# Second pair's layer-norm scaling moved from the GpSimd engine to the Scalar engine, with a new shift term from the Vector engine and per-pair semaphores

A Trainium2 kernel in raw Bass, reviewed for correctness before it was run.

## The reference

~~~python
import numpy as np
import jax
import jax.numpy as jnp
def _softmax(x, axis=-1):
    return jax.nn.softmax(x, axis=axis)
def _gelu(x):
    return jax.nn.gelu(x, approximate=True)
def _silu(x):
    return jax.nn.silu(x)
def _sigmoid(x):
    return jax.nn.sigmoid(x)
def _layernorm(x, axis=-1, eps=1e-05):
    m = jnp.mean(x, axis=axis, keepdims=True)
    v = jnp.var(x, axis=axis, keepdims=True)
    return (x - m) / jnp.sqrt(v + eps)
def _scatter_add(tgt, idx, src, axis=0):
    return tgt.at[idx].add(src)
def _segment_sum(src, seg, n):
    return jax.ops.segment_sum(src, seg, n)
kernel_name = 'mk_conv_seq_d2_conv_nchw256_r4_c5ac1e'
def setup_inputs(seed: int=0):
    np.random.seed(seed)
    _w = jnp.asarray
    def _rec_inputs():
        import jax
        import jax.numpy as jnp
        _gk = jax.random.key(seed)
        x = -0.0002928 + 1 * jax.random.normal(jax.random.fold_in(_gk, 1), (4, 64, 16, 16), jnp.float32)
        return x
    x = _rec_inputs()
    def _L0_conv_setup():
        import jax, jax.numpy as jnp
        import numpy as np
        GROUPS = 8
        EPS = 1e-05
        def group_norm(x, gamma, beta):
            B, C, H, W = x.shape
            xr = x.reshape(B, GROUPS, C // GROUPS, H * W)
            mu = xr.mean(axis=(2, 3), keepdims=True)
            var = xr.var(axis=(2, 3), keepdims=True)
            xn = (xr - mu) * jax.lax.rsqrt(var + EPS)
            xn = xn.reshape(B, C, H * W)
            return xn * gamma[None, :, None] + beta[None, :, None]
        key = jax.random.key(seed)
        k1, k2, k3 = jax.random.split(key, 3)
        B, C, H, W = (4, 64, 16, 16)
        x = jax.random.normal(k1, (B, C, H, W), dtype=jnp.float32)
        gamma = jnp.ones((C,), dtype=jnp.float32)
        beta = jnp.zeros((C,), dtype=jnp.float32)
        w_qkv = jax.random.normal(k2, (3 * C, C), dtype=jnp.float32) * C ** (-0.5)
        w_proj = jax.random.normal(k3, (C, C), dtype=jnp.float32) * C ** (-0.5)
        b_proj = jnp.zeros((C,), dtype=jnp.float32)
        return {'x': x, 'gamma': gamma, 'beta': beta, 'w_qkv': w_qkv, 'w_proj': w_proj, 'b_proj': b_proj}
    _L0_conv_all = _L0_conv_setup()
    _L0_conv_in = {k: v for k, v in _L0_conv_all.items() if k in ('gamma', 'beta', 'w_qkv', 'w_proj', 'b_proj')}
    del _L0_conv_all
    def _L1_conv_setup():
        import jax, jax.numpy as jnp
        import numpy as np
        D_MODEL = 64
        D_STATE = 32
        D_CONV = 4
        HEADDIM = 16
        NHEADS = D_MODEL // HEADDIM
        D_INNER = D_MODEL
        CONV_DIM = D_INNER + 2 * D_STATE
        D_IN_PROJ = 2 * D_INNER + 2 * D_STATE + NHEADS
        EPS = 1e-05
        def _mamba2_core(u, in_w, conv_w, conv_b, dt_bias, A_log, Dp, rms_w, out_w):
            b, L, _ = u.shape
            zxbcdt = jnp.einsum('bld,ed->ble', u, in_w)
            z = zxbcdt[..., :D_INNER]
            xBC = zxbcdt[..., D_INNER:D_INNER + CONV_DIM]
            dt = jax.nn.softplus(zxbcdt[..., -NHEADS:] + dt_bias)
            xc = jax.lax.conv_general_dilated(xBC.transpose(0, 2, 1), conv_w[:, None, :], (1,), [(D_CONV - 1, 0)], dimension_numbers=('NCH', 'OIH', 'NCH'), feature_group_count=CONV_DIM)
            xBC = jax.nn.silu((xc + conv_b[None, :, None]).transpose(0, 2, 1))
            xs = xBC[..., :D_INNER].reshape(b, L, NHEADS, HEADDIM)
            Bm = xBC[..., D_INNER:D_INNER + D_STATE]
            Cm = xBC[..., D_INNER + D_STATE:]
            A = -jnp.exp(A_log)
            def step(state, inp):
                dt_t, x_t, B_t, C_t = inp
                dA = jnp.exp(dt_t * A)
                state = state * dA[:, :, None, None] + (dt_t[:, :, None] * x_t)[..., None] * B_t[:, None, None, :]
                y_t = jnp.einsum('bhpn,bn->bhp', state, C_t)
                return (state, y_t)
            state0 = jnp.zeros((b, NHEADS, HEADDIM, D_STATE), u.dtype)
            _, ys = jax.lax.scan(step, state0, (dt.transpose(1, 0, 2), xs.transpose(1, 0, 2, 3), Bm.transpose(1, 0, 2), Cm.transpose(1, 0, 2)))
            y = ys.transpose(1, 0, 2, 3) + Dp[None, None, :, None] * xs
            y = y.reshape(b, L, D_INNER)
            y = y * jax.nn.silu(z)
            y = y * jax.lax.rsqrt(jnp.mean(y * y, axis=-1, keepdims=True) + EPS) * rms_w
            return jnp.einsum('bld,ed->ble', y, out_w)
        key = jax.random.key(seed)
        ks = jax.random.split(key, 12)
        b, h, w = (4, 32, 32)
        x = jax.random.normal(ks[0], (b, D_MODEL, h, w), jnp.float32)
        s = 0.02
        params = {'norm_g': jnp.ones((D_MODEL,), jnp.float32), 'norm_b': jnp.zeros((D_MODEL,), jnp.float32), 'in_w': jax.random.normal(ks[1], (D_IN_PROJ, D_MODEL), jnp.float32) * s, 'conv_w': jax.random.normal(ks[2], (CONV_DIM, D_CONV), jnp.float32) * 0.1, 'conv_b': jnp.zeros((CONV_DIM,), jnp.float32), 'dt_bias': jax.random.normal(ks[3], (NHEADS,), jnp.float32) * 0.1, 'A_log': jnp.log(jax.random.uniform(ks[4], (NHEADS,), jnp.float32, 1.0, 16.0)), 'Dp': jnp.ones((NHEADS,), jnp.float32), 'rms_w': jnp.ones((D_INNER,), jnp.float32), 'out_w': jax.random.normal(ks[5], (D_MODEL, D_INNER), jnp.float32) * s, 'se1_w': jax.random.normal(ks[6], (D_MODEL // 4, D_MODEL), jnp.float32) * s, 'se1_b': jnp.zeros((D_MODEL // 4,), jnp.float32), 'se2_w': jax.random.normal(ks[7], (D_MODEL, D_MODEL // 4), jnp.float32) * s, 'se2_b': jnp.zeros((D_MODEL,), jnp.float32)}
        return {'x': x, **params}
    _L1_conv_all = _L1_conv_setup()
    _L1_conv_in = {k: v for k, v in _L1_conv_all.items() if k in ('norm_g', 'norm_b', 'in_w', 'conv_w', 'conv_b', 'dt_bias', 'A_log', 'Dp', 'rms_w', 'out_w', 'se1_w', 'se1_b', 'se2_w', 'se2_b')}
    del _L1_conv_all
    return {'x': x, 'L0_conv_gamma': _L0_conv_in['gamma'], 'L0_conv_beta': _L0_conv_in['beta'], 'L0_conv_w_qkv': _L0_conv_in['w_qkv'], 'L0_conv_w_proj': _L0_conv_in['w_proj'], 'L0_conv_b_proj': _L0_conv_in['b_proj'], 'L1_conv_norm_g': _L1_conv_in['norm_g'], 'L1_conv_norm_b': _L1_conv_in['norm_b'], 'L1_conv_in_w': _L1_conv_in['in_w'], 'L1_conv_conv_w': _L1_conv_in['conv_w'], 'L1_conv_conv_b': _L1_conv_in['conv_b'], 'L1_conv_dt_bias': _L1_conv_in['dt_bias'], 'L1_conv_A_log': _L1_conv_in['A_log'], 'L1_conv_Dp': _L1_conv_in['Dp'], 'L1_conv_rms_w': _L1_conv_in['rms_w'], 'L1_conv_out_w': _L1_conv_in['out_w'], 'L1_conv_se1_w': _L1_conv_in['se1_w'], 'L1_conv_se1_b': _L1_conv_in['se1_b'], 'L1_conv_se2_w': _L1_conv_in['se2_w'], 'L1_conv_se2_b': _L1_conv_in['se2_b']}
def reference(x, L0_conv_gamma, L0_conv_beta, L0_conv_w_qkv, L0_conv_w_proj, L0_conv_b_proj, L1_conv_norm_g, L1_conv_norm_b, L1_conv_in_w, L1_conv_conv_w, L1_conv_conv_b, L1_conv_dt_bias, L1_conv_A_log, L1_conv_Dp, L1_conv_rms_w, L1_conv_out_w, L1_conv_se1_w, L1_conv_se1_b, L1_conv_se2_w, L1_conv_se2_b):
    import jax
    import jax.numpy as jnp
    def _L0_conv_ref(x, gamma, beta, w_qkv, w_proj, b_proj):
        import jax, jax.numpy as jnp
        import numpy as np
        GROUPS = 8
        EPS = 1e-05
        def group_norm(x, gamma, beta):
            B, C, H, W = x.shape
            xr = x.reshape(B, GROUPS, C // GROUPS, H * W)
            mu = xr.mean(axis=(2, 3), keepdims=True)
            var = xr.var(axis=(2, 3), keepdims=True)
            xn = (xr - mu) * jax.lax.rsqrt(var + EPS)
            xn = xn.reshape(B, C, H * W)
            return xn * gamma[None, :, None] + beta[None, :, None]
        B, C, H, W = x.shape
        N = H * W
        xn = group_norm(x, gamma, beta)
        qkv = jnp.einsum('oc,bcn->bon', w_qkv, xn)
        q, k, v = jnp.split(qkv, 3, axis=1)
        scores = jnp.einsum('bcn,bcm->bnm', q, k) * C ** (-0.5)
        attn = jax.nn.softmax(scores, axis=-1)
        out = jnp.einsum('bcm,bnm->bcn', v, attn)
        y = jnp.einsum('oc,bcn->bon', w_proj, out) + b_proj[None, :, None]
        return x + y.reshape(B, C, H, W)
    def _L1_conv_ref(x, norm_g, norm_b, in_w, conv_w, conv_b, dt_bias, A_log, Dp, rms_w, out_w, se1_w, se1_b, se2_w, se2_b):
        import jax, jax.numpy as jnp
        import numpy as np
        D_MODEL = 64
        D_STATE = 32
        D_CONV = 4
        HEADDIM = 16
        NHEADS = D_MODEL // HEADDIM
        D_INNER = D_MODEL
        CONV_DIM = D_INNER + 2 * D_STATE
        D_IN_PROJ = 2 * D_INNER + 2 * D_STATE + NHEADS
        EPS = 1e-05
        def _mamba2_core(u, in_w, conv_w, conv_b, dt_bias, A_log, Dp, rms_w, out_w):
            b, L, _ = u.shape
            zxbcdt = jnp.einsum('bld,ed->ble', u, in_w)
            z = zxbcdt[..., :D_INNER]
            xBC = zxbcdt[..., D_INNER:D_INNER + CONV_DIM]
            dt = jax.nn.softplus(zxbcdt[..., -NHEADS:] + dt_bias)
            xc = jax.lax.conv_general_dilated(xBC.transpose(0, 2, 1), conv_w[:, None, :], (1,), [(D_CONV - 1, 0)], dimension_numbers=('NCH', 'OIH', 'NCH'), feature_group_count=CONV_DIM)
            xBC = jax.nn.silu((xc + conv_b[None, :, None]).transpose(0, 2, 1))
            xs = xBC[..., :D_INNER].reshape(b, L, NHEADS, HEADDIM)
            Bm = xBC[..., D_INNER:D_INNER + D_STATE]
            Cm = xBC[..., D_INNER + D_STATE:]
            A = -jnp.exp(A_log)
            def step(state, inp):
                dt_t, x_t, B_t, C_t = inp
                dA = jnp.exp(dt_t * A)
                state = state * dA[:, :, None, None] + (dt_t[:, :, None] * x_t)[..., None] * B_t[:, None, None, :]
                y_t = jnp.einsum('bhpn,bn->bhp', state, C_t)
                return (state, y_t)
            state0 = jnp.zeros((b, NHEADS, HEADDIM, D_STATE), u.dtype)
            _, ys = jax.lax.scan(step, state0, (dt.transpose(1, 0, 2), xs.transpose(1, 0, 2, 3), Bm.transpose(1, 0, 2), Cm.transpose(1, 0, 2)))
            y = ys.transpose(1, 0, 2, 3) + Dp[None, None, :, None] * xs
            y = y.reshape(b, L, D_INNER)
            y = y * jax.nn.silu(z)
            y = y * jax.lax.rsqrt(jnp.mean(y * y, axis=-1, keepdims=True) + EPS) * rms_w
            return jnp.einsum('bld,ed->ble', y, out_w)
        b, c, h, w = x.shape
        L = h * w
        u = x.transpose(0, 2, 3, 1).reshape(b, L, c)
        mu = jnp.mean(u, axis=-1, keepdims=True)
        var = jnp.mean((u - mu) ** 2, axis=-1, keepdims=True)
        u = (u - mu) * jax.lax.rsqrt(var + EPS) * norm_g + norm_b
        out = _mamba2_core(u, in_w, conv_w, conv_b, dt_bias, A_log, Dp, rms_w, out_w)
        out_img = out.reshape(b, h, w, c).transpose(0, 3, 1, 2)
        pooled = jnp.mean(out_img, axis=(2, 3))
        hdn = jax.nn.relu(pooled @ se1_w.T + se1_b)
        attn = jax.nn.sigmoid(hdn @ se2_w.T + se2_b)
        return x + out_img * attn[:, :, None, None]
    def _gn(v, G=32, eps=1e-05):
        B_, C_, H_, W_ = v.shape
        g = v.reshape(B_, G, C_ // G, H_, W_)
        m = jnp.mean(g, axis=(2, 3, 4), keepdims=True)
        s = jnp.var(g, axis=(2, 3, 4), keepdims=True)
        return ((g - m) / jnp.sqrt(s + eps)).reshape(v.shape)
    def _ln_c(v, eps=1e-06):
        m = jnp.mean(v, axis=1, keepdims=True)
        s = jnp.var(v, axis=1, keepdims=True)
        return (v - m) / jnp.sqrt(s + eps)
    def _ln_t(v, eps=1e-05):
        m = jnp.mean(v, axis=-1, keepdims=True)
        s = jnp.var(v, axis=-1, keepdims=True)
        return (v - m) / jnp.sqrt(s + eps)
    def _to_tokens(v):
        B_, C_, H_, W_ = v.shape
        return v.reshape(B_, C_, H_ * W_).transpose(0, 2, 1)
    def _from_tokens(t, like):
        B_, C_, H_, W_ = like.shape
        return t.transpose(0, 2, 1).reshape(B_, C_, H_, W_)
    x = _L0_conv_ref(x, L0_conv_gamma, L0_conv_beta, L0_conv_w_qkv, L0_conv_w_proj, L0_conv_b_proj)
    x = _L1_conv_ref(x, L1_conv_norm_g, L1_conv_norm_b, L1_conv_in_w, L1_conv_conv_w, L1_conv_conv_b, L1_conv_dt_bias, L1_conv_A_log, L1_conv_Dp, L1_conv_rms_w, L1_conv_out_w, L1_conv_se1_w, L1_conv_se1_b, L1_conv_se2_w, L1_conv_se2_b)
    return x
_drawn_inputs = setup_inputs
def setup_inputs(seed=0):
    import zlib
    import numpy as np
    out = dict(_drawn_inputs(seed))
    spreads = {'L0_conv_gamma': (1.0, 0.2),
     'L0_conv_beta': (0.0, 0.1),
     'L0_conv_b_proj': (0.0, 0.1),
     'L1_conv_norm_g': (1.0, 0.6),
     'L1_conv_norm_b': (0.0, 0.8),
     'L1_conv_conv_b': (0.0, 0.1),
     'L1_conv_Dp': (1.0, 0.6),
     'L1_conv_rms_w': (1.0, 0.6),
     'L1_conv_se1_b': (0.0, 2.0),
     'L1_conv_se2_b': (0.0, 0.8)}
    factors = {'L1_conv_dt_bias': 64.0,
     'L1_conv_A_log': 8.0,
     'L1_conv_se1_w': 64.0,
     'L1_conv_se2_w': 24.942}
    for name, (base, spread) in spreads.items():
        noise = np.random.default_rng([zlib.crc32(name.encode()), seed]).standard_normal(out[name].shape)
        drawn = base * np.exp(spread * noise) if base else spread * noise
        out[name] = jnp.asarray(drawn.astype(out[name].dtype))
    for name, factor in factors.items():
        out[name] = (out[name] * factor).astype(out[name].dtype)
    return out
~~~

## The kernel before

This version passed the check below.

Parts that the change does not touch are left out, as marked.

~~~python
import concourse.bass as bass
from concourse import mybir
from contextlib import ExitStack
import math
B, C, N = 4, 64, 256
BP = 2
PAIRS = B // BP
T = 128
NT = N // T
K = NT * BP
GROUP = C // 8
NH, HD, DS = 4, 16, 32
TAPS = 4
HID = C // 4
OC = C + HID
LEAD = TAPS - 1
UP = N + LEAD
EPS = 1e-5
SOFTPLUS = 11
WARM = {
    ("start", 0): 3584,
    ("group", 0): 2048,
}
E_GAMMA, E_BETA, E_QP, E_KV, E_BPROJ = 0, 1, 2, 66, 194
E_COLS = 258
L_NG, L_NB, L_RMS, L_D, L_CONVB, L_SE2B, L_SE1B = 0, 1, 2, 3, 4, 6, 7
L_DTB, L_ALOG, L_INW, L_WZ, L_WDT = 12, 16, 20, 148, 276
L_OUTW, L_OUTWT, L_SE1T, L_SE2T = 284, 412, 476, 492
L_PICK, L_TAPS = 620, 622
L_COLS = 1134
# ... lines 31 to 39 left out
def attention_mamba_kernel(nc: bass.Bass, x: bass.AP, early: bass.AP, late: bass.AP, out: bass.AP):
    fp32 = mybir.dt.float32
    ALU = mybir.AluOpType
    ACT = mybir.ActivationFunctionType
    AX = mybir.AxisListType
    ART = artanh_coefficients(4)
    x_v = x.rearrange("(p b) c h w -> p (b c) (h w)", b=BP)
    out_v = out.rearrange("(p b) c h w -> p (b c) (h w)", b=BP)
    ctx = ExitStack()
    with ctx:
        def sb(name, shape):
            return ctx.enter_context(nc.sbuf_tensor(name, shape, fp32))
        busy = ctx.enter_context(nc.sbuf_tensor("busy", [128, 512], mybir.dt.bfloat16))
        def sem(name):
            return ctx.enter_context(nc.semaphore(name))
        xc = sb("xc", [128, PAIRS, N])
        pe_ = sb("params_early", [128, E_COLS])
        pl = sb("params_late", [128, L_COLS])
        ident = sb("ident", [128, 128])
        group_mean = sb("group_mean", [128, 128])
        after = sb("after", [128, 128])
        upto = sb("upto", [128, 128])
        minus_half = sb("minus_half", [128, 4])
        mix = sb("mix", [128, 2, 128])
        conv_w = sb("conv_w", [128, TAPS, 128])
        outw = sb("outw", [128, BP, OC])
        ones = sb("ones", [128, 1])
        neg_a = sb("neg_a", [128, NH])
        half_bias = sb("half_bias", [128, 3])
        rms_gain = sb("rms_gain", [128, 1])
        gst = sb("gst", [128, PAIRS, 6])
        gmv = sb("gmv", [128, PAIRS, 2])
        gsq = sb("gsq", [128, PAIRS])
        gin = sb("gin", [128, 3, PAIRS])
        gve = sb("gve", [128, PAIRS])
        grs = sb("grs", [128, PAIRS])
        xg = sb("xg", [128, PAIRS, N])
        xn = sb("xn", [128, PAIRS, N])
        keys = sb("keys", [128, PAIRS, N])
        vals = sb("vals", [128, PAIRS, K, C + 1])
        xT = sb("xT", [128, PAIRS, K, C])
        neg_max = sb("neg_max", [128, PAIRS, BP, NT])
        prob = sb("prob", [128, PAIRS, BP, NT, N])
        probT = sb("probT", [128, PAIRS, BP, NT, N])
        rden = sb("rden", [128, PAIRS, BP, NT])
        h = sb("h", [128, PAIRS, K, C])
        hT = sb("hT", [128, PAIRS, N])
        lst = sb("lst", [128, PAIRS, K, 6])
        lmv = sb("lmv", [128, PAIRS, K, 2])
        lve = sb("lve", [128, PAIRS, BP, NT])
        lrs = sb("lrs", [128, PAIRS, BP, NT])
        u = sb("u", [128, PAIRS, NT, BP, C])
        uc = sb("uc", [128, PAIRS, UP])
        half_t = sb("half_t", [128, PAIRS, BP, N])
        s = sb("s", [128, PAIRS, BP, N])
        cs = sb("cs", [128, PAIRS, N])
        zt = sb("zt", [128, PAIRS, N])
        zg = sb("zg", [128, PAIRS, N])
        dx = sb("dx", [128, PAIRS, K, NH])
        dn = sb("dn", [128, PAIRS * K * NH])
        de = sb("de", [128, PAIRS * K * NH])
        dd = sb("dd", [128, PAIRS * K * NH])
        dr = sb("dr", [128, PAIRS * K * NH])
        dz = sb("dz", [128, PAIRS * K * NH])
        dw = sb("dw", [128, PAIRS * K * NH])
        dq = sb("dq", [128, 2, PAIRS * K * NH])
        dt = sb("dt", [128, PAIRS, K, NH])
        a = sb("a", [128, PAIRS, K, NH])
        am = sb("am", [128, PAIRS, K, NH, T])
        decay = sb("decay", [128, PAIRS, K, NH, T])
        gm = sb("gm", [128, PAIRS, K, T])
        att = sb("att", [128, PAIRS, K, NH, T])
        dtx = sb("dtx", [128, PAIRS, K * NH // 2, 4, HD])
        bT = sb("bT", [128, PAIRS, BP, DS])
        wdtx = sb("wdtx", [128, PAIRS, BP, C])
# ... lines 115 to 130 left out
        bank = [ctx.enter_context(nc.psum_tensor(f"bank{i}", [128, 512], fp32)) for i in range(8)]
# ... lines 132 to 147 left out
        ps_sT = bank[6]
        ps_G = [bank[7], bank[3]]
        ps_S = [bank[1], bank[2]]
        ps_ys = [bank[5], bank[4]]
        ps_mid = bank[6]
        ps_o = [bank[5], bank[4]]
        ps_out = bank[7]
        ps_se = bank[0]
        s_x = [sem(f"s_x{p}") for p in range(PAIRS)]
        s_early, s_late, s_out = sem("s_early"), sem("s_late"), sem("s_out")
        s_zero, s_ident, s_group, s_masks = sem("s_zero"), sem("s_ident"), sem("s_group"), sem("s_masks")
        s_mixkp, s_mixvp, s_mixk, s_mixv = sem("s_mixkp"), sem("s_mixvp"), sem("s_mixk"), sem("s_mixv")
        s_gst, s_gmv, s_gsq, s_gin = sem("s_gst"), sem("s_gmv"), sem("s_gsq"), sem("s_gin")
        s_gg, s_gve, s_grs = sem("s_gg"), sem("s_gve"), sem("s_grs")
        s_xg, s_xn0, s_xn1 = sem("s_xg"), sem("s_xn0"), sem("s_xn1")
        s_busy, s_pad = sem("s_busy"), sem("s_pad")
        s_xTp, s_xT = sem("s_xTp"), sem("s_xT")
        s_keysp, s_valsp, s_vals = sem("s_keysp"), sem("s_valsp"), sem("s_vals")
        s_keys = [sem(f"s_keys{p}") for p in range(PAIRS)]
        s_score, s_max, s_prob, s_probTp = sem("s_score"), sem("s_max"), sem("s_prob"), sem("s_probTp")
        s_probT = sem("s_probT")
        s_y, s_h, s_hTp, s_hT = sem("s_y"), sem("s_h"), sem("s_hTp"), sem("s_hT")
        s_lve, s_lrs, s_u, s_uTp = sem("s_lve"), sem("s_lrs"), sem("s_u"), sem("s_uTp")
        s_uc = sem("s_uc")
        s_wconv, s_outwp, s_outw = sem("s_wconv"), sem("s_outwp"), sem("s_outw")
        s_nega, s_half, s_Gc = sem("s_nega"), sem("s_half"), sem("s_Gc")
        s_conv = [sem(f"s_conv{w}") for w in range(2)]
        s_half_t, s_half_v, s_ycx = sem("s_half_t"), sem("s_half_v"), sem("s_ycx")
        s_s, s_cs = sem("s_s"), sem("s_cs")
        s_dtp, s_zp, s_zt, s_zg, s_dx = sem("s_dtp"), sem("s_zp"), sem("s_zt"), sem("s_zg"), sem("s_dx")
        s_dn, s_de, s_softplus = sem("s_dn"), sem("s_de"), sem("s_softplus")
        s_am, s_S, s_decay = sem("s_am"), sem("s_S"), sem("s_decay")
        s_sT, s_dtx, s_bT, s_G, s_gm, s_att = (sem("s_sT"), sem("s_dtx"), sem("s_bT"), sem("s_G"),
                                               sem("s_gm"), sem("s_att"))
        s_wdtx, s_statep, s_state, s_awide, s_carry = (sem("s_wdtx"), sem("s_statep"), sem("s_state"),
                                                       sem("s_awide"), sem("s_carry"))
        s_inter, s_ys, s_yc, s_y2, s_ysq = sem("s_inter"), sem("s_ys"), sem("s_yc"), sem("s_y2"), sem("s_ysq")
        s_ysum = sem("s_ysum")
        s_o, s_yve, s_yrs = sem("s_o"), sem("s_yve"), sem("s_yrs")
        s_q3, s_o3, s_outp = sem("s_q3"), sem("s_o3"), sem("s_outp")
        s_hidp, s_hid, s_gatep, s_gatet = sem("s_hidp"), sem("s_hid"), sem("s_gatep"), sem("s_gatet")
        s_res = sem("s_res")
        s_vec, s_act = sem("s_vec"), sem("s_act")
        s_bn = sem("s_bn")
        block = ctx.enter_context(nc.Block())
        @block.sync
        def _(sync):
# ... lines 195 to 199 left out
            sync.wait_ge(s_out, 16 * PAIRS)
        @block.gpsimd
        def _(pool):
            nc.gpsimd.memset(group_mean[:, :], 1.0 / GROUP).then_inc(s_zero, 1)
            nc.gpsimd.memset(ident[:, :], 0.0).then_inc(s_zero, 1)
            nc.gpsimd.memset(minus_half[:, :], -0.5).then_inc(s_zero, 1)
            nc.gpsimd.memset(mix[:, :, :], 0.0).then_inc(s_zero, 1)
            pool.wait_ge(s_zero, 4)
            gv = group_mean[:, :].rearrange("c (g j) -> c g j", j=GROUP)
            gpat = [[-GROUP, 128 // GROUP], [0, GROUP]]
            nc.gpsimd.affine_select(out=gv, in_=gv, compare_op=ALU.is_ge, fill=0.0, base=0, pattern=gpat,
                                    channel_multiplier=1).then_inc(s_group, 1)
            pool.wait_ge(s_group, 1)
            nc.gpsimd.affine_select(out=gv, in_=gv, compare_op=ALU.is_ge, fill=0.0, base=GROUP - 1,
                                    pattern=[[GROUP, 128 // GROUP], [0, GROUP]],
                                    channel_multiplier=-1).then_inc(s_group, 1)
            nc.gpsimd.affine_select(out=ident[:, :], in_=ident[:, :], compare_op=ALU.not_equal, fill=1.0,
                                    base=0, pattern=[[-1, 128]], channel_multiplier=1).then_inc(s_ident, 1)
            pool.wait_ge(s_gve, PAIRS)
            nc.gpsimd.tensor_tensor(grs[:, :], gve[:, :], minus_half[:, 0:PAIRS], ALU.pow).then_inc(s_grs, 1)
            pool.wait_ge(s_xn0, 1)
            nc.gpsimd.memset(vals[:, :, :, C:C + 1], 1.0).then_inc(s_zero, 1)
            nc.gpsimd.memset(after[:, :], 1.0).then_inc(s_zero, 1)
            nc.gpsimd.memset(upto[:, :], 1.0).then_inc(s_zero, 1)
            nc.gpsimd.memset(uc[:, :, 0:LEAD], 0.0).then_inc(s_zero, 1)
            pool.wait_ge(s_zero, 8)
            nc.gpsimd.affine_select(out=after[:, :], in_=after[:, :], compare_op=ALU.is_gt, fill=0.0, base=0,
                                    pattern=[[-1, 128]], channel_multiplier=1).then_inc(s_masks, 1)
            nc.gpsimd.affine_select(out=upto[:, :], in_=upto[:, :], compare_op=ALU.is_ge, fill=0.0, base=0,
                                    pattern=[[1, 128]], channel_multiplier=-1).then_inc(s_masks, 1)
            pool.wait_ge(s_late, 16)
            nc.gpsimd.tensor_tensor(
                conv_w[:, :, :], pl[:, L_INW:L_INW + 128].unsqueeze(1).to_broadcast([128, TAPS, 128]),
                pl[:, L_TAPS:L_TAPS + TAPS * 128].rearrange("p (k c) -> p k c", k=TAPS), ALU.mult).then_inc(s_wconv, 1)
            nc.gpsimd.memset(cs[:, :, T:N], 0.0).then_inc(s_pad, 1)
            nc.gpsimd.memset(state[:, :, :, :], 0.0).then_inc(s_pad, 1)
            nc.gpsimd.memset(ones[:, :], 1.0).then_inc(s_pad, 1)
            nc.gpsimd.memset(outw[:, :, :], 0.0).then_inc(s_pad, 1)
            nc.gpsimd.memset(dtx[:, :, :, :, :], 0.0).then_inc(s_pad, 1)
            def layer_rstd(p, b):
                pool.wait_ge(s_lve, BP * p + b + 1)
                nc.gpsimd.tensor_tensor(lrs[:, p, b, :], lve[:, p, b, :], minus_half[:, 0:NT], ALU.pow)\
                    .then_inc(s_lrs, 1)
            def layer_scale(p, b):
                pool.wait_ge(s_lrs, BP * p + b + 1)
                for i in range(NT):
                    k = BP * i + b
                    nc.gpsimd.tensor_scalar(u[:, p, i, b, :], h[:, p, k, :], lmv[:, p, k, 0:1],
                                            lrs[:, p, b, i:i + 1], ALU.subtract, ALU.mult).then_inc(s_u, 1)
            def masked_decay(p, k):
                pool.wait_ge(s_softplus, SOFTPLUS)
                nc.gpsimd.affine_select(
                    out=am[:, p, k, :, :], in_=a[:, p, k, :].unsqueeze(2).to_broadcast([128, NH, T]),
                    compare_op=ALU.is_ge, fill=0.0, base=0, pattern=[[0, NH], [1, T]],
                    channel_multiplier=-1).then_inc(s_am, 1)
            def mask_products(p):
                pool.wait_ge(s_Gc, BP * (p + 1))
                nc.gpsimd.affine_select(out=gm[:, p, :, :], in_=gm[:, p, :, :], compare_op=ALU.is_ge, fill=0.0, base=0,
                                        pattern=[[0, K], [1, T]], channel_multiplier=-1).then_inc(s_gm, 1)
            def wide_decay(p):
                pool.wait_ge(s_softplus, SOFTPLUS)
                nc.gpsimd.tensor_copy(a_wide[:, p, :, :, :],
                                      a[:, p, BP:K, :].unsqueeze(3).to_broadcast([128, BP, NH, HD]))\
                    .then_inc(s_awide, 1)
            def rms_rstd(p, i):
                pool.wait_ge(s_yve, NT * p + i + 1)
                nc.gpsimd.tensor_tensor(yrs[:, p, BP * i:BP * i + BP], yve[:, p, BP * i:BP * i + BP],
                                        minus_half[:, 0:BP], ALU.pow).then_inc(s_yrs, 1)
            layer_rstd(0, 0)
            layer_rstd(0, 1)
            layer_rstd(1, 0)
            layer_scale(1, 0)
            layer_rstd(1, 1)
            layer_scale(1, 1)
            masked_decay(0, 0)
            masked_decay(0, 1)
            masked_decay(0, 2)
            mask_products(0)
            masked_decay(0, 3)
            masked_decay(1, 0)
            masked_decay(1, 1)
            wide_decay(0)
            masked_decay(1, 2)
            wide_decay(1)
            masked_decay(1, 3)
            mask_products(1)
            rms_rstd(0, 0)
            rms_rstd(0, 1)
            rms_rstd(1, 0)
            rms_rstd(1, 1)
        @block.scalar
        def _(act):
            done = [0]
            def link(ins):
                done[0] += 1
                ins.then_inc(s_act, 1)
# ... lines 296 to 315 left out
            def group_norm(p):
                act.wait_ge(s_grs, 1)
                act.wait_ge(s_xg, PAIRS)
                nc.scalar.activation(xn[:, p, :], xg[:, p, :], ACT.Identity, scale=grs[:, p:p + 1],
                                     bias=pe_[:, E_BETA:E_BETA + 1]).then_inc(s_xn1, 1)
            def keys_copy(p):
                act.wait_ge(s_keysp, p + 1)
                nc.scalar.activation(keys[:, p, :], ps_keys[p][:, 0:N], ACT.Copy, scale=C ** -0.5)\
                    .then_inc(s_keys[p], 1)
            def values_copy(p):
                act.wait_ge(s_valsp, p + 1)
                nc.scalar.activation(vals[:, p, :, 0:C],
                                     ps_vals[p][:, 0:N].rearrange("p (k c) -> p k c", k=K), ACT.Copy)\
                    .then_inc(s_vals, 1)
            def softmax(p, b):
                act.wait_ge(s_max, BP * p + b + 1)
                for i in range(NT):
                    nc.scalar.activation(prob[:, p, b, i, :], ps_score[p][b][:, N * i:N * i + N], ACT.Exp,
                                         bias=neg_max[:, p, b, i:i + 1]).then_inc(s_prob, 1)
            def probT_copy(p, b):
                act.wait_ge(s_probTp, BP * p + b + 1)
                nc.scalar.activation(probT[:, p, b, :, :].rearrange("p i n -> p (i n)"), ps_probT[b][:, :],
                                     ACT.Copy).then_inc(s_probT, 1)
            def h_copy():
                act.wait_ge(s_hTp, 1)
                nc.scalar.activation(hT[:, :, :].rearrange("p q n -> p (q n)"), ps_hT[:, :], ACT.Copy).then_inc(s_hT, 1)
            def weights():
                act.wait_ge(s_half, 2)
                act.wait_ge(s_pad, 4)
                act.wait_ge(s_outwp, 1)
                for b in range(BP):
                    rows = slice(C * b, C * b + C)
                    nc.scalar.activation(outw[rows, b, 0:C], pl[rows, L_OUTWT:L_OUTWT + C], ACT.Identity,
                                         scale=rms_gain[rows, :]).then_inc(s_outw, 1)
                    nc.scalar.activation(outw[rows, b, C:OC], ps_excited[rows, 0:HID], ACT.Identity,
                                         scale=rms_gain[rows, :]).then_inc(s_outw, 1)
            def layer_affine(p):
                if p == 0:
                    act.wait_ge(s_zero, 7)
                act.wait_ge(s_uTp, p + 1)
                nc.scalar.activation(uc[:, p, LEAD:LEAD + N], ps_uT[:, 0:N], ACT.Identity,
                                     scale=pl[:, L_NG:L_NG + 1], bias=pl[:, L_NB:L_NB + 1]).then_inc(s_uc, 1)
            def gate_tanh(p):
                act.wait_ge(s_zp, p + 1)
                nc.scalar.activation(zt[:, p, :], ps_z[:, N:2 * N], ACT.Tanh, scale=0.5).then_inc(s_zt, 1)
            def conv_tanh(p, w):
                act.wait_ge(s_half, 2)
                act.wait_ge(s_conv[w], BP * (p + 1))
                nc.scalar.activation(half_t[:, p, w, :], ps_conv[p][w][:, 0:N], ACT.Tanh, scale=0.5,
                                     bias=half_bias[:, w:w + 1]).then_inc(s_half_t, 1)
                act.wait_ge(s_half_t, 2 * p + w + 1)
                nc.scalar.activation(ps_conv[p][w][:, 0:N], ps_conv[p][w][:, 0:N], ACT.Identity, scale=0.5,
                                     bias=half_bias[:, w:w + 1]).then_inc(s_half_v, 1)
            def c_copy(p):
                if p == 0:
                    act.wait_ge(s_pad, 1)
                act.wait_ge(s_s, 2 * p + 2)
                for b in range(BP):
                    at = bc_rows(b)
# ... lines 375 to 389 left out
            def chunk_state(p):
                if p == 0:
                    act.wait_ge(s_pad, 2)
                act.wait_ge(s_statep, p + 1)
                for b in range(BP):
# ... lines 395 to 402 left out
            def squeeze(p):
                act.wait_ge(s_hidp, p + 1)
                nc.scalar.activation(hidden[:, p, :], ps_se[0:BP * HID, 0:BP], ACT.Relu, scale=2.0 / N,
                                     bias=pl[0:BP * HID, L_SE1B:L_SE1B + 1]).then_inc(s_hid, 1)
            def excite(p):
                act.wait_ge(s_gatep, p + 1)
                nc.scalar.activation(gate_t[:, p:p + 1], ps_se[:, BP:BP + 1], ACT.Tanh, scale=0.5,
                                     bias=half_bias[:, 2:3]).then_inc(s_gatet, 1)
            mix_keys()
            mix_values()
            group_norm(1)
            keys_copy(0)
            late_constants()
            values_copy(0)
            softmax(0, 0)
            softmax(0, 1)
            probT_copy(0, 0)
            softmax(1, 0)
            probT_copy(0, 1)
            probT_copy(1, 0)
            softmax(1, 1)
            probT_copy(1, 1)
            layer_affine(0)
            conv_tanh(0, 0)
            layer_affine(1)
            conv_tanh(0, 1)
            dt_exp()
            c_copy(0)
            gate_tanh(0)
            products_copy(0)
            weights()
            h_copy()
            conv_tanh(1, 0)
            decays(0, 0)
            gate_tanh(1)
            decays(0, 1)
            conv_tanh(1, 1)
            decays(0, 2)
            decays(0, 3)
            chunk_state(0)
            c_copy(1)
            square(0, 0)
            products_copy(1)
            decays(1, 0)
            square(0, 1)
            decays(1, 1)
# ... lines 449 to 458 left out
        def _(dve):
# ... lines 460 to 471 left out
            dve.wait_ge(s_gmv, PAIRS)
            nc.vector.tensor_tensor(gsq[:, :], gmv[:, :, 0], gmv[:, :, 0], ALU.mult).then_inc(s_gsq, 1)
            nc.vector.tensor_copy(gin[:, 0, :], gmv[:, :, 0]).then_inc(s_gin, 1)
            nc.vector.tensor_scalar(gin[:, 1, :], gmv[:, :, 0], -1.0, None, ALU.mult).then_inc(s_gin, 1)
            dve.wait_ge(s_gsq, 1)
            nc.vector.scalar_tensor_tensor(gin[:, 2, :], gmv[:, :, 1], EPS, gsq[:, :], ALU.add, ALU.add)\
                .then_inc(s_gin, 1)
            dve.wait_ge(s_gg, 1)
            for p in range(PAIRS):
                nc.vector.tensor_scalar(gve[:, p:p + 1], ps_group[:, p:p + 1], ps_group[:, PAIRS + p:PAIRS + p + 1],
                                        ps_group[:, 2 * PAIRS + p:2 * PAIRS + p + 1], ALU.mult, ALU.add)\
                    .then_inc(s_gve, 1)
            dve.wait_ge(s_early, 16)
            for p in range(PAIRS):
                nc.vector.tensor_scalar(xg[:, p, :], xc[:, p, :], ps_group[:, p:p + 1],
                                        pe_[:, E_GAMMA:E_GAMMA + 1], ALU.subtract, ALU.mult).then_inc(s_xg, 1)
            dve.wait_ge(s_grs, 1)
            dve.wait_ge(s_xg, 1)
            nc.vector.tensor_scalar(xn[:, 0, :], xg[:, 0, :], grs[:, 0:1], pe_[:, E_BETA:E_BETA + 1],
                                    ALU.mult, ALU.add).then_inc(s_xn0, 1)
            def tokens(p):
                dve.wait_ge(s_xTp, PAIRS)
# ... lines 494 to 497 left out
            def keys_copy(p):
                dve.wait_ge(s_keysp, p + 1)
                nc.vector.tensor_scalar(keys[:, p, :], ps_keys[p][:, 0:N], C ** -0.5, None,
                                        ALU.mult).then_inc(s_keys[p], 1)
            def values_copy(p):
                dve.wait_ge(s_valsp, p + 1)
# ... lines 504 to 509 left out
            def residual(p, b):
                dve.wait_ge(s_y, BP * p + b + 1)
                yv = ps_y[b][:, 0:NT * (C + 1)].rearrange("p (i c) -> p i c", i=NT)
                link(nc.vector.reciprocal(rden[:, p, b, :], yv[:, :, C]))
                dve.wait_ge(s_xT, PAIRS)
                for i in range(NT):
                    k = BP * i + b
                    nc.vector.scalar_tensor_tensor(h[:, p, k, :], yv[:, i, 0:C], rden[:, p, b, i:i + 1],
                                                   xT[:, p, k, :], ALU.mult, ALU.add).then_inc(s_h, 1)
            def layer_stats(p, b):
                done_h, done_bn = NT * (BP * p + b), 2 * NT * (BP * p + b)
                for i in range(NT):
                    dve.wait_ge(s_h, done_h + i + 1)
                    nc.vector.bn_stats(lst[:, p, BP * i + b, :], h[:, p, BP * i + b, :]).then_inc(s_bn, 1)
                for i in range(NT):
                    dve.wait_ge(s_bn, done_bn + i + 1)
                    nc.vector.bn_aggr(lmv[:, p, BP * i + b, :], lst[:, p, BP * i + b, :]).then_inc(s_bn, 1)
                dve.wait_ge(s_bn, done_bn + 2 * NT)
                nc.vector.tensor_scalar(lve[:, p, b, :], lmv[:, p, b:K:BP, 1], EPS, None, ALU.add)\
                    .then_inc(s_lve, 1)
            def layer_scale(p, b):
                dve.wait_ge(s_lrs, BP * p + b + 1)
                for i in range(NT):
                    k = BP * i + b
                    nc.vector.tensor_scalar(u[:, p, i, b, :], h[:, p, k, :], lmv[:, p, k, 0:1],
                                            lrs[:, p, b, i:i + 1], ALU.subtract, ALU.mult).then_inc(s_u, 1)
            def dt_argument():
                dve.wait_ge(s_dtp, PAIRS)
                nc.vector.tensor_tensor(dx[:, :, :, :].rearrange("p q k h -> p (q k) h"),
                                        ps_dt[:, 0:PAIRS * K * NH].rearrange("p (k h) -> p k h", h=NH),
                                        pl[:, L_DTB:L_DTB + NH].unsqueeze(1).to_broadcast([128, PAIRS * K, NH]),
                                        ALU.add).then_inc(s_dx, 1)
            def dt_magnitude():
                dve.wait_ge(s_dx, 1)
                dxf = dx[:, :, :, :].rearrange("p q k h -> p (q k h)")
                nc.vector.scalar_tensor_tensor(dn[:, :], dxf, -1.0, dxf, ALU.mult, ALU.min)\
                    .then_inc(s_dn, 1)
            def softplus(step):
                e, d, r, z, w = de[:, :], dd[:, :], dr[:, :], dz[:, :], dw[:, :]
                q = [dq[:, 0, :], dq[:, 1, :]]
                if step == 0:
                    dve.wait_ge(s_de, 1)
                else:
                    dve.wait_ge(s_softplus, step)
                if step == 0:
                    ins = nc.vector.tensor_scalar(d, e, 2.0, None, ALU.add)
                elif step == 1:
                    ins = nc.vector.reciprocal(r, d)
                elif step == 2:
                    ins = nc.vector.tensor_tensor(z, e, r, ALU.mult)
                elif step == 3:
                    ins = nc.vector.tensor_tensor(w, z, z, ALU.mult)
                elif step == 4:
                    ins = nc.vector.tensor_scalar(q[0], w, ART[4], None, ALU.mult)
                elif step < 8:
                    ins = nc.vector.scalar_tensor_tensor(q[step % 2 == 1], q[step % 2 == 0], ART[8 - step], w,
                                                         ALU.add, ALU.mult)
                elif step == 8:
                    ins = nc.vector.scalar_tensor_tensor(q[0], q[1], ART[0], z, ALU.add, ALU.mult)
                elif step == 9:
                    ins = nc.vector.scalar_tensor_tensor(dt[:, :, :, :].rearrange("p q k h -> p (q k h)"),
                                                         dx[:, :, :, :].rearrange("p q k h -> p (q k h)"), 0.0, q[0],
                                                         ALU.max, ALU.add)
                else:
                    dve.wait_ge(s_nega, 1)
                    ins = nc.vector.tensor_tensor(a[:, :, :, :].rearrange("p q k h -> p (q k) h"),
                                                  dt[:, :, :, :].rearrange("p q k h -> p (q k) h"),
                                                  neg_a[:, :].unsqueeze(1).to_broadcast([128, PAIRS * K, NH]), ALU.mult)
                ins.then_inc(s_softplus, 1)
            def conv_silu(p, w):
                dve.wait_ge(s_half_v, 2 * p + w + 1)
                nc.vector.scalar_tensor_tensor(s[:, p, w, :], half_t[:, p, w, :], 1.0, ps_conv[p][w][:, 0:N],
                                               ALU.add, ALU.mult).then_inc(s_s, 1)
            def gate_silu(p):
                dve.wait_ge(s_zt, p + 1)
                nc.vector.scalar_tensor_tensor(zg[:, p, :], zt[:, p, :], 1.0, ps_z[:, N:2 * N],
                                               ALU.add, ALU.mult).then_inc(s_zg, 1)
            def token_inputs(p):
                dve.wait_ge(s_sT, p + 1)
                dve.wait_ge(s_softplus, 10)
                if p == 0:
                    dve.wait_ge(s_pad, 5)
                nc.vector.tensor_tensor(
                    dtx[:, p, :, 0:4:3, :], ps_sT[:, 0:N].rearrange("p (g q d) -> p g q d", q=2, d=HD),
                    dt[:, p, :, :].rearrange("p k (g q) -> p (k g) q", q=2).unsqueeze(3)
                    .to_broadcast([128, K * NH // 2, 2, HD]), ALU.mult).then_inc(s_dtx, 1)
                nc.vector.tensor_copy(bT[:, p, :, :], ps_sT[:, N:N + T].rearrange("p (b c) -> p b c", b=BP)[:, :, 0:DS])\
                    .then_inc(s_bT, 1)
            def weigh(p, k):
                if k == 0:
                    dve.wait_ge(s_gm, p + 1)
                dve.wait_ge(s_decay, K * p + k + 1)
                nc.vector.tensor_tensor(att[:, p, k, :, :], decay[:, p, k, :, :],
                                        gm[:, p, k, :].unsqueeze(1).to_broadcast([128, NH, T]), ALU.mult)\
                    .then_inc(s_att, 1)
            def state_inputs(p):
                dve.wait_ge(s_decay, K * p + BP)
                dve.wait_ge(s_dtx, p + 1)
                nc.vector.tensor_tensor(
                    wdtx[:, p, :, :].rearrange("p b (g q d) -> p (b g) q d", q=2, d=HD), dtx[:, p, 0:NH, 0:4:3, :],
                    decay[:, p, 0:BP, :, T - 1:T].rearrange("p b (g q) t -> p (b g) q t", q=2)
                    .to_broadcast([128, NH, 2, HD]), ALU.mult).then_inc(s_wdtx, 1)
            def carried(p):
                dve.wait_ge(s_inter, p + 1)
                dve.wait_ge(s_carry, p + 1)
                nc.vector.tensor_tensor(yc[:, p, :], ps_mid[:, 128:128 + T], carry[:, p, :], ALU.mult)\
                    .then_inc(s_yc, 1)
                dve.wait_ge(s_yc, p + 1)
                nc.vector.scalar_tensor_tensor(ycx[:, p, :], s[:, p, 0, T:N], pl[:, L_D:L_D + 1], yc[:, p, :],
                                               ALU.mult, ALU.add).then_inc(s_ycx, 1)
            def gated(p, i):
                dve.wait_ge(s_ys, K * p + BP * (i + 1))
                dve.wait_ge(s_zg, p + 1)
                at = slice(T * i, T * i + T)
                if i == 0:
                    nc.vector.scalar_tensor_tensor(ysum[:, p, at], s[:, p, 0, at], pl[:, L_D:L_D + 1],
                                                   ps_ys[i][:, 0:T], ALU.mult, ALU.add).then_inc(s_ysum, 1)
                else:
                    dve.wait_ge(s_ycx, p + 1)
                    nc.vector.tensor_tensor(ysum[:, p, at], ps_ys[i][:, 0:T], ycx[:, p, :], ALU.add).then_inc(s_ysum, 1)
                dve.wait_ge(s_ysum, NT * p + i + 1)
                nc.vector.tensor_tensor(y2[:, p, at], ysum[:, p, at], zg[:, p, at], ALU.mult).then_inc(s_y2, 1)
            def sum_of_squares(p, i):
                dve.wait_ge(s_o, NT * p + i + 1)
# ... lines 634 to 638 left out
            def rms_scale(p, i):
                dve.wait_ge(s_yrs, NT * p + i + 1)
                ov = ps_o[i][:, 0:BP * OC].rearrange("p (b c) -> p b c", b=BP)
                nc.vector.tensor_tensor(o3[:, p, i, :].rearrange("p (b c) -> p b c", b=BP), ov[:, :, 0:C],
                                        yrs[:, p, BP * i:BP * i + BP].unsqueeze(2).to_broadcast([128, BP, C]),
                                        ALU.mult).then_inc(s_o3, 1)
            def finish(p):
                dve.wait_ge(s_outp, NT * (p + 1))
                dve.wait_ge(s_hT, 1)
                link(nc.vector.tensor_tensor(base[:, p, :], ps_out[:, 0:N], hT[:, p, :], ALU.add))
                dve.wait_ge(s_gatet, p + 1)
                nc.vector.scalar_tensor_tensor(res[:, p, :], ps_out[:, 0:N], gate_t[:, p:p + 1], base[:, p, :],
                                               ALU.mult, ALU.add).then_inc(s_res, 1)
            row_max(0, 0)
            keys_copy(1)
            row_max(0, 1)
            values_copy(1)
            tokens(0)
            tokens(1)
            row_max(1, 0)
            row_max(1, 1)
            residual(0, 0)
            layer_stats(0, 0)
            residual(0, 1)
            layer_stats(0, 1)
            layer_scale(0, 0)
            layer_scale(0, 1)
            residual(1, 0)
            layer_stats(1, 0)
            residual(1, 1)
            layer_stats(1, 1)
            conv_silu(0, 0)
            dt_argument()
            dt_magnitude()
            conv_silu(0, 1)
            softplus(0)
            softplus(1)
            softplus(2)
            softplus(3)
            softplus(4)
            gate_silu(0)
            softplus(5)
            softplus(6)
            softplus(7)
            softplus(8)
            softplus(9)
            softplus(10)
            conv_silu(1, 0)
            token_inputs(0)
            gate_silu(1)
            state_inputs(0)
            weigh(0, 0)
            weigh(0, 1)
            weigh(0, 2)
            weigh(0, 3)
# ... lines 694 to 717 left out
        def _(pe):
# ... lines 719 to 799 left out
                last.then_inc(s_hTp, 1)
            def weights():
                pe.wait_ge(s_late, 16)
                pe.wait_ge(s_prob, K)
                mm(ps_excited[:, 0:HID], pl[0:C, L_OUTW:L_OUTW + 2 * C], pl[0:C, L_SE1T:L_SE1T + HID],
                   start=True, stop=True).then_inc(s_outwp, 1)
            def hold_clock(where):
                mm(where[:, :], busy[:, 0:128], busy[:, :], start=True, stop=True)
            def hold_attention(i):
                pe.wait_ge(s_prob, K)
                hold_clock(ps_excited)
            def hold_scan(i):
                pe.wait_ge(s_prob, K)
                hold_clock(ps_spare)
            def hold_output(i):
                pe.wait_ge(s_zg, PAIRS)
                hold_clock(ps_se)
            def transpose_u(p):
                if p == 0:
                    pe.wait_ge(s_probT, B)
                else:
                    pe.wait_ge(s_uc, p)
                pe.wait_ge(s_u, K * (p + 1))
                for i in range(NT):
                    last = nc.tensor.transpose(ps_uT[:, T * i:T * i + T],
                                               u[:, p, i, :, :].rearrange("p b c -> p (b c)"), ident[:, :])
                last.then_inc(s_uTp, 1)
            def project_dt(p):
                if p == 0:
                    pe.wait_ge(s_late, 16)
                    pe.wait_ge(s_prob, NT * (BP + 1))
                pe.wait_ge(s_uc, p + 1)
                for i in range(NT):
                    at = LEAD + T * i
                    last = mm(ps_dt[:, K * NH * p + BP * NH * i:K * NH * p + BP * NH * (i + 1)], uc[:, p, at:at + T],
                              pl[:, L_WDT:L_WDT + BP * NH], start=True, stop=True)
                last.then_inc(s_dtp, 1)
            def project_z(p):
                pe.wait_ge(s_dx, 1)
                if p > 0:
                    pe.wait_ge(s_zg, p)
                pe.wait_ge(s_uc, p + 1)
                mm(ps_z[:, N:2 * N], pl[:, L_WZ:L_WZ + 128], uc[:, p, LEAD:LEAD + N],
                   start=True, stop=True).then_inc(s_zp, 1)
            def convolve(p):
# ... lines 845 to 1032 left out
def kernel(**inputs):
# ... lines 1034 to 1065 left out
    late = np.concatenate([
# ... lines 1067 to 1071 left out
        stacked(f["L1_conv_out_w"].T), top(f["L1_conv_se1_w"].T), diagonal(f["L1_conv_se2_w"].T),
        diagonal(np.ones((C, 1), np.float32)), row(f["L1_conv_conv_w"].T.reshape(-1))], axis=1)
    fp32 = mybir.dt.float32
    nc = bacc.Bacc("TRN2", target_bir_lowering=False, num_devices=1)
    arrays = {"in_x": np.ascontiguousarray(f["x"]), "in_early": early, "in_late": late}
    args = [nc.dram_tensor(n, v.shape, fp32, kind="ExternalInput").ap() for n, v in arrays.items()]
    args.append(nc.dram_tensor("out_0", f["x"].shape, fp32, kind="ExternalOutput").ap())
# ... lines 1079 to 1082 left out
~~~

## The change

The second pair's layer-norm application leaves the slow GpSimd queue and becomes one Scalar-engine affine per token block, `u = lrs * h + lnm`. The Vector engine supplies the shift `lnm = -mean * rstd` in a small `scalar_tensor_tensor` for each batch. `s_u` is split into one semaphore per pair. The `ones` tile is dropped and the later `s_pad` counts each move down by one.

~~~diff
--- before.py
+++ after.py
@@ -62,9 +62,8 @@
         minus_half = sb("minus_half", [128, 4])
         mix = sb("mix", [128, 2, 128])
         conv_w = sb("conv_w", [128, TAPS, 128])
         outw = sb("outw", [128, BP, OC])
-        ones = sb("ones", [128, 1])
         neg_a = sb("neg_a", [128, NH])
         half_bias = sb("half_bias", [128, 3])
         rms_gain = sb("rms_gain", [128, 1])
         gst = sb("gst", [128, PAIRS, 6])
@@ -88,8 +87,9 @@
         lmv = sb("lmv", [128, PAIRS, K, 2])
         lve = sb("lve", [128, PAIRS, BP, NT])
         lrs = sb("lrs", [128, PAIRS, BP, NT])
         u = sb("u", [128, PAIRS, NT, BP, C])
+        lnm = sb("lnm", [128, BP, NT])
         uc = sb("uc", [128, PAIRS, UP])
         half_t = sb("half_t", [128, PAIRS, BP, N])
         s = sb("s", [128, PAIRS, BP, N])
         cs = sb("cs", [128, PAIRS, N])
@@ -166,9 +166,10 @@
         s_keys = [sem(f"s_keys{p}") for p in range(PAIRS)]
         s_score, s_max, s_prob, s_probTp = sem("s_score"), sem("s_max"), sem("s_prob"), sem("s_probTp")
         s_probT = sem("s_probT")
         s_y, s_h, s_hTp, s_hT = sem("s_y"), sem("s_h"), sem("s_hTp"), sem("s_hT")
-        s_lve, s_lrs, s_u, s_uTp = sem("s_lve"), sem("s_lrs"), sem("s_u"), sem("s_uTp")
+        s_lve, s_lrs, s_lnm, s_uTp = sem("s_lve"), sem("s_lrs"), sem("s_lnm"), sem("s_uTp")
+        s_u = [sem(f"s_u{p}") for p in range(PAIRS)]
         s_uc = sem("s_uc")
         s_wconv, s_outwp, s_outw = sem("s_wconv"), sem("s_outwp"), sem("s_outw")
         s_nega, s_half, s_Gc = sem("s_nega"), sem("s_half"), sem("s_Gc")
         s_conv = [sem(f"s_conv{w}") for w in range(2)]
@@ -232,21 +233,14 @@
                 conv_w[:, :, :], pl[:, L_INW:L_INW + 128].unsqueeze(1).to_broadcast([128, TAPS, 128]),
                 pl[:, L_TAPS:L_TAPS + TAPS * 128].rearrange("p (k c) -> p k c", k=TAPS), ALU.mult).then_inc(s_wconv, 1)
             nc.gpsimd.memset(cs[:, :, T:N], 0.0).then_inc(s_pad, 1)
             nc.gpsimd.memset(state[:, :, :, :], 0.0).then_inc(s_pad, 1)
-            nc.gpsimd.memset(ones[:, :], 1.0).then_inc(s_pad, 1)
             nc.gpsimd.memset(outw[:, :, :], 0.0).then_inc(s_pad, 1)
             nc.gpsimd.memset(dtx[:, :, :, :, :], 0.0).then_inc(s_pad, 1)
             def layer_rstd(p, b):
                 pool.wait_ge(s_lve, BP * p + b + 1)
                 nc.gpsimd.tensor_tensor(lrs[:, p, b, :], lve[:, p, b, :], minus_half[:, 0:NT], ALU.pow)\
                     .then_inc(s_lrs, 1)
-            def layer_scale(p, b):
-                pool.wait_ge(s_lrs, BP * p + b + 1)
-                for i in range(NT):
-                    k = BP * i + b
-                    nc.gpsimd.tensor_scalar(u[:, p, i, b, :], h[:, p, k, :], lmv[:, p, k, 0:1],
-                                            lrs[:, p, b, i:i + 1], ALU.subtract, ALU.mult).then_inc(s_u, 1)
             def masked_decay(p, k):
                 pool.wait_ge(s_softplus, SOFTPLUS)
                 nc.gpsimd.affine_select(
                     out=am[:, p, k, :, :], in_=a[:, p, k, :].unsqueeze(2).to_broadcast([128, NH, T]),
@@ -267,11 +261,9 @@
                                         minus_half[:, 0:BP], ALU.pow).then_inc(s_yrs, 1)
             layer_rstd(0, 0)
             layer_rstd(0, 1)
             layer_rstd(1, 0)
-            layer_scale(1, 0)
             layer_rstd(1, 1)
-            layer_scale(1, 1)
             masked_decay(0, 0)
             masked_decay(0, 1)
             masked_decay(0, 2)
             mask_products(0)
@@ -340,16 +332,21 @@
                 act.wait_ge(s_hTp, 1)
                 nc.scalar.activation(hT[:, :, :].rearrange("p q n -> p (q n)"), ps_hT[:, :], ACT.Copy).then_inc(s_hT, 1)
             def weights():
                 act.wait_ge(s_half, 2)
-                act.wait_ge(s_pad, 4)
+                act.wait_ge(s_pad, 3)
                 act.wait_ge(s_outwp, 1)
                 for b in range(BP):
                     rows = slice(C * b, C * b + C)
                     nc.scalar.activation(outw[rows, b, 0:C], pl[rows, L_OUTWT:L_OUTWT + C], ACT.Identity,
                                          scale=rms_gain[rows, :]).then_inc(s_outw, 1)
                     nc.scalar.activation(outw[rows, b, C:OC], ps_excited[rows, 0:HID], ACT.Identity,
                                          scale=rms_gain[rows, :]).then_inc(s_outw, 1)
+            def layer_scale(p, b):
+                act.wait_ge(s_lnm, b + 1)
+                for i in range(NT):
+                    nc.scalar.activation(u[:, p, i, b, :], h[:, p, BP * i + b, :], ACT.Identity,
+                                         scale=lrs[:, p, b, i:i + 1], bias=lnm[:, b, i:i + 1]).then_inc(s_u[p], 1)
             def layer_affine(p):
                 if p == 0:
                     act.wait_ge(s_zero, 7)
                 act.wait_ge(s_uTp, p + 1)
@@ -422,8 +419,10 @@
             probT_copy(1, 0)
             softmax(1, 1)
             probT_copy(1, 1)
             layer_affine(0)
+            layer_scale(1, 0)
+            layer_scale(1, 1)
             conv_tanh(0, 0)
             layer_affine(1)
             conv_tanh(0, 1)
             dt_exp()
@@ -531,9 +530,13 @@
                 dve.wait_ge(s_lrs, BP * p + b + 1)
                 for i in range(NT):
                     k = BP * i + b
                     nc.vector.tensor_scalar(u[:, p, i, b, :], h[:, p, k, :], lmv[:, p, k, 0:1],
-                                            lrs[:, p, b, i:i + 1], ALU.subtract, ALU.mult).then_inc(s_u, 1)
+                                            lrs[:, p, b, i:i + 1], ALU.subtract, ALU.mult).then_inc(s_u[p], 1)
+            def layer_shift(p, b):
+                dve.wait_ge(s_lrs, BP * p + b + 1)
+                nc.vector.scalar_tensor_tensor(lnm[:, b, :], lmv[:, p, b:K:BP, 0], -1.0, lrs[:, p, b, :],
+                                               ALU.mult, ALU.mult).then_inc(s_lnm, 1)
             def dt_argument():
                 dve.wait_ge(s_dtp, PAIRS)
                 nc.vector.tensor_tensor(dx[:, :, :, :].rearrange("p q k h -> p (q k) h"),
                                         ps_dt[:, 0:PAIRS * K * NH].rearrange("p (k h) -> p k h", h=NH),
@@ -587,9 +590,9 @@
             def token_inputs(p):
                 dve.wait_ge(s_sT, p + 1)
                 dve.wait_ge(s_softplus, 10)
                 if p == 0:
-                    dve.wait_ge(s_pad, 5)
+                    dve.wait_ge(s_pad, 4)
                 nc.vector.tensor_tensor(
                     dtx[:, p, :, 0:4:3, :], ps_sT[:, 0:N].rearrange("p (g q d) -> p g q d", q=2, d=HD),
                     dt[:, p, :, :].rearrange("p k (g q) -> p (k g) q", q=2).unsqueeze(3)
                     .to_broadcast([128, K * NH // 2, 2, HD]), ALU.mult).then_inc(s_dtx, 1)
@@ -667,8 +670,10 @@
             layer_stats(1, 0)
             residual(1, 1)
             layer_stats(1, 1)
             conv_silu(0, 0)
+            layer_shift(1, 0)
+            layer_shift(1, 1)
             dt_argument()
             dt_magnitude()
             conv_silu(0, 1)
             softplus(0)
@@ -818,9 +823,9 @@
                 if p == 0:
                     pe.wait_ge(s_probT, B)
                 else:
                     pe.wait_ge(s_uc, p)
-                pe.wait_ge(s_u, K * (p + 1))
+                pe.wait_ge(s_u[p], K)
                 for i in range(NT):
                     last = nc.tensor.transpose(ps_uT[:, T * i:T * i + T],
                                                u[:, p, i, :, :].rearrange("p b c -> p (b c)"), ident[:, :])
                 last.then_inc(s_uTp, 1)
~~~

## The check

The check is the build for the chip, then a run in the instruction-level simulator with its race detector on. The run must end, and the outputs must be finite and agree with the reference within bounds. The ways it can end:

A. it passes
B. a data race: two accesses to the same memory (SBUF, PSUM or DRAM) that nothing orders, a PSUM bank conflict among them
C. a semaphore race: a wait that different increments can meet, or an increment or clear that is not ordered with a wait and can change what the wait sees
D. deadlock or hang: instructions wait on each other for ever, whether the build finds the cycle, the simulator stops, or the run times out
E. NaN or inf turns up in an output or on the way
F. wrong values: finite, but they differ from the reference by more than the check allows
G. a read of memory that was never written or still holds another tile's data, or an access out of bounds
H. the build refuses the kernel: no space, an operand or instruction that the hardware rules do not allow, or a check of the builder such as low-precision accumulation
I. the chip stops the program with an error

## The review, before the run

**Cross-engine order of the new handoff (least trust).** The chain for pair 1 is now Pool `layer_rstd(1, b)`, then DVE `layer_shift(1, b)`, then ACT `layer_scale(1, b)`, then PE `transpose_u(1)`. Each link has a wait, so the data flow itself is acyclic. What remains is where the calls sit in each engine's program. The Trainium skill (PSUM — Partial Sum Buffer) describes the ScalarE and VectorE queues as strict FIFO, so a blocked wait holds everything behind it.

The ACT program reads `layer_affine(0)`, `layer_scale(1, 0)`, `layer_scale(1, 1)`, `conv_tanh(0, 0)`. The DVE program reads `layer_stats(1, 1)`, `conv_silu(0, 0)`, `layer_shift(1, 0)`, `layer_shift(1, 1)`.

Working through the values:
- ACT `layer_scale(1, 0)` runs `act.wait_ge(s_lnm, b + 1)`, so it needs `s_lnm >= 1`. The only increment of `s_lnm` is in DVE `layer_shift`.
- DVE reaches `layer_shift(1, 0)` only after `conv_silu(0, 0)`, which runs `dve.wait_ge(s_half_v, 2 * p + w + 1)`, so it needs `s_half_v >= 1`.
- In the code shown, `s_half_v` is incremented only by the second activation of ACT `conv_tanh`. The first such call, `conv_tanh(0, 0)`, stands after both `layer_scale` calls.

ACT therefore waits for DVE with `s_lnm = 0`, and DVE waits for ACT with `s_half_v = 0`. Neither value can change. No branch or timing avoids this, because both orders are fixed in straight-line code.

In the earlier version Pool did the scaling and waited only on `s_lrs`, so `conv_tanh(0, 0)` depended on nothing DVE did after `conv_silu(0, 0)`. The new edge closes the loop. The other engines then stop too:
- Pool waits in `masked_decay(0, 0)` for `s_softplus` to reach 11.
- PE waits in `transpose_u(1)` for `s_u[1]` to reach 4, if nothing stops it sooner.
- Sync waits for `s_out` to reach 32.

**Does execution reach the cycle?** `layer_affine(0)` needs `s_uTp >= 1`. PE's `transpose_u(0)` needs `s_u[0] >= 4`, and DVE's two `layer_scale(0, b)` calls give 2 + 2. Pool's `layer_rstd` calls need only `s_lve`. Nothing in the visible code fails before this point.

**`s_u` counts.** Pair 0 receives 4 increments from DVE and pair 1 receives 4 from ACT. Each has its own semaphore and `pe.wait_ge(s_u[p], K)` with K = 4. The split is right.

**`lnm`.** The tile is `[128, BP, NT]` with no pair index, and only pair 1 writes it, once per `b`. Both columns are written before the matching `s_lnm` increment, so there is no reuse hazard.

**`lmv`, `lrs` and `h` for pair 1.** `layer_shift` waits for `s_lrs >= 3`, then 4. That covers Pool's write and, through `s_lve`, the `bn_aggr` writes. ACT's reads of `h` and `lrs` follow from `s_lnm`.

**`s_pad`.** The Pool order is now `cs`, `state`, `outw`, `dtx`, giving 1 to 4. The visible waits of 1, 2, 3 and 4 match. A hidden use of `ones` or a hidden wait for 5 is possible but unlikely.

**Shapes and space.** `lmv[:, p, b:K:BP, 0]` has two elements per partition, matching `lrs[:, p, b, :]`. `lnm` adds 16 bytes per partition. Two more semaphores are no visible concern.

**Numerics.** `rstd*h - mean*rstd` equals `(h - mean)*rstd` up to fp32 rounding.

Placing both `layer_shift` calls before `conv_silu(0, 0)` would remove the cycle. As written it is unconditional.

Chances: A 2%, B 1%, C 1%, D 93%, E 0%, F 1%, G 0%, H 2%, I 0%.

Forecast: D

## The result

The version deadlocked.

~~~text
DeadlockException: Deadlock detected!
simulate(): machine quiescent with 39 timeline(s) still parked — deadlock:
  core 0 I-101: parked on DeviceAcquire { device: Engine { engine: Pool, component: WAIT_STAGE }, role: OTHER, parts: DeviceParts { mask: 65535, mode: 0 } }
  core 0 I-103: parked on DeviceAcquire { device: Engine { engine: Pool, component: WAIT_STAGE }, role: OTHER, parts: DeviceParts { mask: 65535, mode: 0 } }
  core 0 I-105: parked on DeviceAcquire { device: Engine { engine: Pool, component: WAIT_STAGE }, role: OTHER, parts: DeviceParts { mask: 65535, mode: 0 } }
  core 0 I-107: parked on DeviceAcquire { device: Engine { engine: Pool, component: WAIT_STAGE }, role: OTHER, parts: DeviceParts { mask: 65535, mode: 0 } }
  core 0 I-109: parked on DeviceAcquire { device: Engine { engine: Pool, component: WAIT_STAGE }, role: OTHER, parts: DeviceParts { mask: 65535, mode: 0 } }
  core 0 I-111: parked on DeviceAcquire { device: Engine { engine: Pool, component: WAIT_STAGE }, role: OTHER, parts: DeviceParts { mask: 65535, mode: 0 } }
  core 0 I-113: parked on DeviceAcquire { device: Engine { engine: Pool, component: WAIT_STAGE }, role: OTHER, parts: DeviceParts { mask: 65535, mode: 0 } }
  core 0 I-115: parked on DeviceAcquire { device: Engine { engine: Pool, component: WAIT_STAGE }, role: OTHER, parts: DeviceParts { mask: 65535, mode: 0 } }
  core 0 I-121: parked on DeviceAcquire { device: Engine { engine: Pool, component: ISSUE_QUEUE }, role: OTHER, parts: DeviceParts { mask: 65535, mode: 0 } }
  core 0 I-176: parked on SemWait { wait: SyncWait { sync_type: semaphore, id: 143, ant_name: Some("s_lnm"), wait_mode: sem_ge_imm, wait_value: Some(1), wait_reg: None }, receive_overhead_ns: 8 }
  core 0 I-177: parked on DeviceAcquire { device: Engine { engine: Activation, component: WAIT_STAGE }, role: OTHER, parts: DeviceParts { mask: 65535, mode: 0 } }
  core 0 I-179: parked on DeviceAcquire { device: Engine { engine: Activation, component: WAIT_STAGE }, role: OTHER, parts: DeviceParts { mask: 65535, mode: 0 } }
  core 0 I-180: parked on DeviceAcquire { device: Engine { engine: Activation, component: WAIT_STAGE }, role: OTHER, parts: DeviceParts { mask: 65535, mode: 0 } }
  core 0 I-182: parked on DeviceAcquire { device: Engine { engine: Activation, component: WAIT_STAGE }, role: OTHER, parts: DeviceParts { mask: 65535, mode: 0 } }
  core 0 I-385: parked on SemWait { wait: SyncWait { sync_type: semaphore, id: 157, ant_name: Some("s_half_v"), wait_mode: sem_ge_imm, wait_value: Some(1), wait_reg: None }, receive_overhead_ns: 7 }
[cut]
~~~

## The repair

A later version passed the same check. Against the failing version:

~~~diff
--- before.py
+++ after.py
@@ -664,21 +664,21 @@
             layer_stats(0, 0)
             residual(0, 1)
             layer_stats(0, 1)
             layer_scale(0, 0)
             layer_scale(0, 1)
             residual(1, 0)
             layer_stats(1, 0)
             residual(1, 1)
             layer_stats(1, 1)
-            conv_silu(0, 0)
             layer_shift(1, 0)
             layer_shift(1, 1)
+            conv_silu(0, 0)
             dt_argument()
             dt_magnitude()
             conv_silu(0, 1)
             softplus(0)
             softplus(1)
             softplus(2)
             softplus(3)
             softplus(4)
             gate_silu(0)
~~~

## Why

**The fault.** Two waits on two engines each stand ahead of the only visible increment that would satisfy the other.

- On the Scalar engine the order is `layer_affine(0)`, `layer_scale(1, 0)`, `layer_scale(1, 1)`, `conv_tanh(0, 0)`. `layer_scale` begins with `act.wait_ge(s_lnm, b + 1)`. `conv_tanh` contains the one visible increment of `s_half_v`, on its second activation.
- On the Vector engine the order is `layer_stats(1, 1)`, `conv_silu(0, 0)`, `layer_shift(1, 0)`, `layer_shift(1, 1)`. `conv_silu` begins with `dve.wait_ge(s_half_v, 2 * p + w + 1)`. `layer_shift` contains the one visible increment of `s_lnm`.

With both orders placed, the cycle reads as follows. The Scalar engine stops at `layer_scale(1, 0)` until the Vector engine runs `layer_shift(1, 0)`. The Vector engine cannot get there, because it stops at `conv_silu(0, 0)` until the Scalar engine runs `conv_tanh(0, 0)`, which stands after `layer_scale(1, 0)`.

**How the message comes about.** The report names both ends.

- `I-176` is parked on `s_lnm` with `wait_value: Some(1)`. The value `b + 1` is 1 only for `b = 0`, and the only such call in the code shown is `layer_scale(1, 0)`.
- `I-385` is parked on `s_half_v` with `wait_value: Some(1)`. The value `2 * p + w + 1` is 1 only for `p = 0, w = 0`, which is `conv_silu(0, 0)`.
- The entries from `I-177` to `I-182` are Activation instructions queued behind, held at `WAIT_STAGE`. The Pool entries are a backlog as well.

In the earlier version Pool did this scaling. It waited on `s_lrs`, and no Scalar-engine instruction had to wait for it before `conv_tanh(0, 0)`. Nothing the Scalar engine needed before that call lay behind `conv_silu(0, 0)`, and that version passed.

**The repair.** It moves one call: `conv_silu(0, 0)` now stands after `layer_shift(1, 0)` and `layer_shift(1, 1)`. Those two need only `s_lrs` at 3 and 4. Pool's `layer_rstd(1, 0)` and `layer_rstd(1, 1)` give these after `s_lve`, which the Vector engine has already raised in `layer_stats`. So `s_lnm` reaches 2 with no help from `conv_tanh(0, 0)`, both `layer_scale` calls go through, and `conv_tanh(0, 0)` can then raise `s_half_v`.

Both shifts have to come first. `layer_scale(1, 1)` also stands before `conv_tanh(0, 0)` and waits for `s_lnm` at 2, so moving `layer_shift(1, 0)` alone should leave the same cycle one count later (not run).

This cures the fault. No wait was dropped or lowered; the edge that closed the cycle is gone, and the later version passed the same check. The diff holds no unrelated line. The split of `s_u`, the new `s_pad` counts, the removal of `ones` and the `lnm` tile stay as they were, so none of them was at fault.

**Not settled.** The report is cut, so it does not show which semaphore the head of the Pool queue, the Tensor engine or the Sync engine waited on. Moving `layer_scale` behind `conv_tanh(0, 0)` on the Scalar engine might also break the cycle. That was not run, and it depends on the order of the Tensor engine's program, part of which is left out.

## On a chip

The same wait cycle should hang the chip: the two semaphore waits stand in fixed program order and neither increment can happen. The Trainium skill, "Debugging Trainium Hangs", lists an unsatisfiable set of semaphore waits as a usual cause of a kernel-level hang; no run on a chip is shown.

## The review in hindsight

The review was right. The deciding step was to write the call order of both engines side by side and put values on the two waits: "ACT therefore waits for DVE with `s_lnm = 0`, and DVE waits for ACT with `s_half_v = 0`." The printed part of the report names these two semaphores, each with wait value 1. The review also compared with the earlier version, where Pool did the scaling and no such edge existed, and it proposed the reordering that the repair made.

One small flaw does not touch the forecast. "Sync waits for `s_out` to reach 32" is stated flatly, although left-out lines stand before that wait and could hold Sync earlier. The printed part of the report does not show where Sync stopped.

## What to carry to other kernels

When work moves from one engine to another, the data chain can be free of cycles while the program order is not. For each new wait, find the call that raises its semaphore, then list every wait that stands before that call on its own engine, and check that none of them is met only by something later on the waiting engine, directly or through a third engine. Where its own inputs allow it, place a producer that another engine needs early ahead of a call that waits on that same engine. If the consumer makes several waits before it raises the answering semaphore, all their producers on the other engine must stand ahead of that engine's wait for it.
